# A change to a kernel

A Trainium2 kernel in Tile. Each change is traced through the code before it is run; then its result is given, and at the end why.

## The inputs

From the reference program:

~~~python
kernel_name = 'mk_macaron_d2_jaxref_r8_13ceb9'
~~~

The reference program's inputs, by name, type and shape:

~~~text
L0_attn_x: float32 [8, 256, 128]
L0_attn_w_qkv: float32 [384, 128]
L0_attn_b_qkv: float32 [384]
L0_attn_w_lepe: float32 [128, 1, 3]
L0_attn_b_lepe: float32 [128]
L0_ffn_router_w: float32 [64, 128]
L0_ffn_w_gate: float32 [64, 128, 96]
L0_ffn_w_up: float32 [64, 128, 96]
L0_ffn_w_down: float32 [64, 96, 128]
L0_ffn_ws_gate_up: float32 [128, 192]
L0_ffn_ws_down: float32 [96, 128]
L1_attn_Wq: float32 [128, 1024]
L1_attn_bq: float32 [1024]
L1_attn_Wk: float32 [128, 1024]
L1_attn_Wv: float32 [128, 1024]
L1_attn_Wproj: float32 [1024, 128]
L1_attn_bproj: float32 [128]
L1_attn_Wr: float32 [128, 160]
L1_attn_br: float32 [160]
L1_attn_b_nd: float32 [10, 128]
L1_ffn_Wg: float32 [128, 8]
L1_ffn_bg: float32 [8]
L1_ffn_W1: float32 [8, 128, 512]
L1_ffn_b1: float32 [8, 512]
L1_ffn_W2: float32 [8, 512, 128]
L1_ffn_b2: float32 [8, 128]
~~~

## The kernel

This version passes the check below. Parts that the changes do not touch are left out, as marked.

~~~python
import itertools
import math
from contextlib import ExitStack
import numpy as np
import concourse.bass as bass
import concourse.tile as tile
from concourse import mybir
from concourse._compat import with_exitstack
from concourse.masks import make_identity
F32 = mybir.dt.float32
I32 = mybir.dt.int32
AF = mybir.ActivationFunctionType
ALU = mybir.AluOpType
AX = mybir.AxisListType
PSUM = bass.MemoryType.PSUM
DRAM = bass.MemoryType.DRAM
P = 128
T = 2048
NT = T // P
C = 128
NB0 = 8
N0 = 256
# ... lines 23 to 31 left out
H1 = 16
DQ = 64
NR = 10
MAXLEN = 128
NEG = -1000000000.0
E1 = 8
# ... lines 38 to 40 left out
class Net:
    def __init__(self, ctx, tc, a, out):
# ... lines 43 to 45 left out
        self.const = ctx.enter_context(tc.tile_pool(name="const", bufs=1))
        const = self.const
        self.X = const.tile([P, NT, C], F32, name="X")
# ... lines 49 to 51 left out
        self.I = const.tile([P, P], F32, name="I")
        make_identity(nc, self.I)
        self.eps = const.tile([P, 1], F32, name="eps")
        nc.vector.memset(self.eps, 1e-5)
    def evac(self, i, out, in_):
        if i % 2:
            self.nc.scalar.copy(out, in_)
        else:
            self.nc.vector.tensor_copy(out, in_)
    def layernorm(self, pool, psum, tag, xnT, keep=None):
        nc = self.nc
        st = pool.tile([P, NT, 6], F32, name="ln_st")
        mv = pool.tile([P, NT, 2], F32, name="ln_mv")
        for c in range(NT):
            nc.vector.bn_stats(st[:, c, :], self.X[:, c, :])
        for c in range(NT):
            nc.vector.bn_aggr(mv[:, c, :], st[:, c, :])
        rs = pool.tile([P, NT], F32, name="ln_rs")
        nc.scalar.activation(rs, mv[:, :, 1], AF.Sqrt, bias=self.eps)
        nc.vector.reciprocal(rs, rs)
        for q in range(4):
            ps = psum.tile([P, 512], F32, tag=tag, name="ln_ps")
            for k in range(4):
                c = 4 * q + k
                xn = keep(c) if keep is not None else pool.tile([P, C], F32, name="ln_xn", bufs=4)
                nc.vector.tensor_scalar(
                    xn, self.X[:, c, :], mv[:, c, 0:1], rs[:, c : c + 1], ALU.subtract, ALU.mult
                )
                nc.tensor.transpose(ps[:, k * P : (k + 1) * P], xn, self.I)
            self.evac(q, xnT[:, q * 512 : (q + 1) * 512], ps)
# ... lines 82 to 129 left out
        w["same"] = pool.tile([P, 16], F32, name="w_same")
# ... lines 131 to 165 left out
    def _l0_ffn(self, s, rows, y8):
        nc, tc, w = self.nc, self.tc, self.w0
        big = s.enter_context(tc.tile_pool(name="f0_big", bufs=1))
        xnT = big.tile([P, T], F32, name="f0_xnT")
# ... lines 170 to 173 left out
        psx = s.enter_context(tc.tile_pool(name="f0_psx", bufs=2, space=PSUM))
        NS = E0 // 4
        def gathered(n):
            G = pool.tile([P, 2, XW], F32, name="G", bufs=8)
# ... lines 178 to 186 left out
        def turned(n, G):
            pt = psx.tile([P, 2, P], F32, tag="pt", name="ptx")
# ... lines 189 to 195 left out
            for u in range(2):
                r = slice(64 * u, 64 * u + 64)
                for k, t in enumerate((wc, to)):
                    at = C + k * E0 + 4 * n + u
# ... lines 200 to 217 left out
        def hidden_T(h):
            pt = psx.tile([F0, 2, P], F32, tag="pth", name="pth")
# ... lines 220 to 225 left out
            py = psx.tile([P, 2, C], F32, tag="py", name="py")
# ... lines 227 to 248 left out
        def shared(b):
# ... lines 250 to 259 left out
            ps = psx.tile([P, 2, C], F32, tag="py", name="psh")
# ... lines 261 to 270 left out
        for n in range(NS + 3):
# ... lines 272 to 282 left out
            if n >= 3:
                _, wc, to = turn.pop(n - 3)
# ... lines 285 to 287 left out
    def l0_lists(self, s, xnT, toki, rows):
        nc, tc, w = self.nc, self.tc, self.w0
        big = s.enter_context(tc.tile_pool(name="l0_big", bufs=1))
        pool = s.enter_context(tc.tile_pool(name="l0", bufs=2))
        out_rows = rows[0:T, :].rearrange("(c p) k -> p c k", p=P)
        st = big.tile([P, NT, 6], F32, name="st")
        mv = big.tile([P, NT, 2], F32, name="mv")
# ... lines 295 to 298 left out
        rs = big.tile([P, NT], F32, name="rs")
        nc.scalar.activation(rs, mv[:, :, 1], AF.Sqrt, bias=self.eps)
        nc.vector.reciprocal(rs, rs)
        nb = big.tile([P, NT], F32, name="nb")
        nc.vector.scalar_tensor_tensor(nb, mv[:, :, 0], -1.0, rs, ALU.mult, ALU.mult)
        upto = big.tile([P, NT, E0], F32, name="upto")
        psum = s.enter_context(tc.tile_pool(name="l0_ps", bufs=2, space=PSUM))
        acc = big.tile([P, 4, P], F32, name="acc")
        def quarter(q):
            cs = slice(4 * q, 4 * q + 4)
            full = [P, 4, E0]
            xg = pool.tile([P, 4, XW], F32, name="xg", bufs=3)
            pt = psum.tile([P, 512], F32, tag="pt", name="pt")
            for k in range(4):
                c = 4 * q + k
                nc.scalar.activation(
# ... lines 315 to 317 left out
                    bias=nb[:, c : c + 1],
                    scale=rs[:, c : c + 1],
# ... lines 320 to 324 left out
            pl = psum.tile(full, F32, tag="pg", name="pl")
# ... lines 326 to 331 left out
            pr = pool.tile(full, F32, name="pr", bufs=3)
# ... lines 333 to 372 left out
            at = pool.tile(full, F32, name="at")
# ... lines 374 to 413 left out
        pf = psum.tile([P, 512], F32, tag="pt", name="pf")
# ... lines 415 to 431 left out
    def _l0_attn(self, s, y8, y8_next, dr):
        nc, tc, w = self.nc, self.tc, self.w0
        big = s.enter_context(tc.tile_pool(name="a0_big", bufs=1))
        pool = s.enter_context(tc.tile_pool(name="a0", bufs=2))
        psum = s.enter_context(tc.tile_pool(name="a0_ps", bufs=1, space=PSUM))
        scale = 1.0 / math.sqrt(D0)
        def bank(name):
            return psum.tile([P, 512], F32, tag="ps", name=name, bufs=6)
        zero = big.tile([P, ZW], F32, name="zeros")
        nc.gpsimd.memset(zero, 0.0)
        neg = big.tile([P, P], F32, name="neg")
# ... lines 443 to 445 left out
        ys, lns, xns, xnT = {}, {}, {}, {}
# ... lines 447 to 455 left out
        def norm(b):
            st = pool.tile([P, 2, 6], F32, name="ln_st")
            mv = pool.tile([P, 2, 2], F32, name="ln_mv")
# ... lines 459 to 463 left out
            rs = pool.tile([P, 2], F32, name="ln_rs")
            nc.scalar.activation(rs, mv[:, :, 1], AF.Sqrt, bias=self.eps)
            lns[b] = mv, rs
        def normed(b):
            mv, rs = lns.pop(b)
            nc.vector.reciprocal(rs, rs)
            xs = self.X[:, 2 * b : 2 * b + 2, :]
            xn = pool.tile([P, 2, C], F32, name="ln_xn")
            for u in range(2):
                nc.vector.tensor_scalar(
                    xn[:, u, :], xs[:, u, :], mv[:, u, 0:1], rs[:, u : u + 1],
                    ALU.subtract, ALU.mult,
                )
            xns[b] = xn
        def normed_T(b):
            xn = xns.pop(b)
            ps = psum.tile([P, 512], F32, tag="pt", name="ln_ps")
            for u in range(2):
                nc.tensor.transpose(ps[:, u * P : (u + 1) * P], xn[:, u, :], self.I)
            xnT[b] = pool.tile([P, N0], F32, name="a0_xnT", bufs=3)
            nc.scalar.copy(xnT[b], ps[:, 0:N0])
        NQ, NV = 2, 3
# ... lines 486 to 496 left out
        def heads_T(qk, which, name):
            dst = pool.tile([P, 4, N0], F32, name=name)
            for u in range(2):
                pt = bank("pth")
# ... lines 501 to 511 left out
        def project(b):
            v1 = V1[b % NV]
            f = pool.tile([P, 2, 3 * C], F32, name="qkv", bufs=1)
            for u in range(2):
                pq = bank("pq")
# ... lines 517 to 528 left out
        def rotate(b):
            f, m = F.pop(b), M.pop(b)
            nc.vector.scalar_tensor_tensor(m, f[:, :, 0 : 2 * C], 0.0, m, ALU.max, ALU.add)
            mv = m.rearrange("p u (h i t) -> p u h i t", i=D0 // 2, t=2)
# ... lines 533 to 540 left out
        def place(b):
            qk, r = QK[b % NQ], Rs.pop(b)
# ... lines 543 to 546 left out
        def lepe(b):
            pv = psum.tile([P, 512], F32, tag="pt", name="pv")
# ... lines 549 to 559 left out
        def lepe_sum(b):
            le, vT = les[b]
            for k, off in ((0, 0), (2, 2)):
                nc.vector.scalar_tensor_tensor(
                    le, vT[:, off : off + N0], w["lepe"][:, k : k + 1], le, ALU.mult, ALU.add
                )
        def lepe_add(b):
            le, _ = les.pop(b)
            pl = psum.tile([P, 512], F32, tag="pt", name="pl")
            for u in range(2):
                nc.tensor.transpose(pl[:, u * P : (u + 1) * P], le[:, u * P : (u + 1) * P], self.I)
            xs = self.X[:, 2 * b : 2 * b + 2, :]
            nc.vector.tensor_tensor(
                xs, xs, pl[:, 0:N0].rearrange("p (u c) -> p u c", u=2), ALU.add
            )
        def products(first, second):
            todo, out = [], {}
            for jj in range(2):
                if first is not None:
                    b, i = first
                    h, jp = 2 * i + jj, i % 2
                    ps = out[0, jj] = bank("ps1").rearrange("p (u n) -> p u n", u=2)
                    todo.append((ps, i // 2, 2 * jp + jj, QTs[b], KTs[b], None))
                if second is not None:
                    b, i = second
                    jp = 1 - i % 2
                    ps = out[1, jj] = bank("ps2").rearrange("p (u n) -> p u n", u=2)
                    todo.append((ps, i // 2, 2 * jp + jj, KTs[b], QMs[b, i // 2], 0))
            for u in range(2):
                for ps, g, j, one, two, at in todo:
                    r = slice(32 * j, 32 * j + 32)
                    nc.tensor.matmul(
                        ps[:, u, :],
                        one[r, g, u * P : (u + 1) * P],
                        two[r, :] if at == 0 else two[r, g, :],
# ... lines 595 to 598 left out
        def largest(b, h, ps):
            nc.vector.tensor_reduce(
                QK[b % NQ][:, :, 0, h, D0], ps, AX.X, ALU.max, negate=True
            )
        def with_largest(b, g):
            qm = QMs[b, g] = pool.tile([P, N0], F32, name="QM", bufs=4)
            pt = psum.tile([P, 512], F32, tag="pt", name="ptm")
            for u in range(2):
                nc.tensor.transpose(
                    pt[:, u * P : (u + 1) * P],
                    QK[b % NQ][:, u, 0, 4 * g : 4 * g + 4, :].rearrange("p h i -> p (h i)"),
                    self.I,
                )
            nc.scalar.copy(qm, pt[:, 0:N0])
        def weighted(b, g, PT):
            v1 = V1[b % NV]
            if g % 2 == 0:
                self._po = psum.tile([P, 2, N0], F32, tag="pa", name="po")
                if g == 0:
                    OTs[b] = pool.tile([P, 4, N0], F32, name="OT", bufs=1)
# ... lines 619 to 628 left out
            if g % 2 == 1:
                self.evac(g // 2, OTs[b][:, g - 1 : g + 1, :], po)
        def finish(b):
            OT = OTs.pop(b)
            for u in range(2):
                pt = psum.tile([P, H0, 32], F32, tag=("pt", "pa")[u], name="ptb")
                for g in range(4):
                    nc.tensor.transpose(
                        pt[:, 4 * g : 4 * g + 4, :].rearrange("p h i -> p (h i)"),
                        OT[:, g, u * P : (u + 1) * P],
                        self.I,
                    )
                rc = pool.tile([P, H0], F32, name="rc")
                nc.vector.reciprocal(rc, pt[:, :, D0])
                at = pool.tile([P, C], F32, name="at")
                nc.vector.tensor_tensor(
                    at.rearrange("p (h d) -> p h d", d=D0),
                    pt[:, :, 0:D0],
                    rc.unsqueeze(2).to_broadcast([P, H0, D0]),
                    ALU.mult,
                )
                xs = self.X[:, 2 * b + u, :]
                nc.gpsimd.tensor_tensor(xs, xs, at, ALU.add)
        def ready(b, i):
# ... lines 653 to 658 left out
            elif i == 5:
                KTs[b + 1] = heads_T(QK[(b + 1) % NQ], 1, "KT")
            elif i == 6:
                QTs[b + 1] = heads_T(QK[(b + 1) % NQ], 0, "QT")
        for c in range(2):
            load(c)
        for b in range(2):
# ... lines 666 to 669 left out
            normed(b)
# ... lines 671 to 677 left out
        LAG = 4
        END = 8 * NB0
        PTs = {}
        for n in range(END + LAG + 5):
            b, i = n // 8, n % 8
            first = (b, i) if n < END else None
            m = n - LAG
            second = (m // 8, m % 8) if 0 <= m < END else None
            out = products(first, second)
            if second:
                b2, i2 = second
                if i2 % 2 == 0:
                    PTs[b2, i2 // 2] = pool.tile([P, 4, 2, N0], F32, name="PT", bufs=3)
            for jj in range(2):
                if first:
                    largest(b, 2 * i + jj, out[0, jj])
                if second:
                    j = 2 * (1 - i2 % 2) + jj
                    nc.scalar.activation(
                        PTs[b2, i2 // 2][:, j], out[1, jj], AF.Exp, scale=scale
# ... lines 698 to 701 left out
            k = n - LAG - 3
            if 0 <= k < END and k % 2 == 0:
                b3, g3 = k // 8, (k % 8) // 2
                weighted(b3, g3, PTs.pop((b3, g3)))
            k = n - LAG - 4
            if 0 <= k < END and k % 8 == 6:
                finish(k // 8)
            if first:
# ... lines 710 to 717 left out
                if b + 2 < NB0:
# ... lines 719 to 725 left out
                    elif i == 3:
                        normed(b + 2)
# ... lines 728 to 733 left out
    def load_l1(self, pool):
# ... lines 735 to 787 left out
        for key, src in (("q", "L1_attn_Wq"), ("k", "L1_attn_Wk"), ("v", "L1_attn_Wv")):
            w[key] = pool.tile([P, H1 * DQ], F32, name=f"w_{key}")
            nc.sync.dma_start(w[key], a[src])
        w["proj"] = pool.tile([P, H1 // 2, C], F32, name="w_proj")
        nc.scalar.dma_start(w["proj"], a["L1_attn_Wproj"].rearrange("(k p) c -> p k c", p=P))
        w["bq"] = pool.tile([P, H1 // 2], F32, name="w_bq")
# ... lines 794 to 796 left out
        w["r"] = pool.tile([P, H1, NR], F32, name="w_r")
        nc.scalar.dma_start(w["r"], a["L1_attn_Wr"].rearrange("c (h n) -> c h n", n=NR))
        w["rp"] = pool.tile([P, H1, 32], F32, name="w_rp")
# ... lines 800 to 805 left out
        for j in range(4):
            r = slice(32 * j, 32 * j + NR)
            nc.scalar.dma_start(w["bnd"][r, :], a["b_nd_r"])
            for g in range(4):
                at = (4 * (g % 2) + j) * NR
                nc.scalar.dma_start(
                    w["brp"][r, g : g + 1], a["br_t"][at : at + NR, g // 2 : g // 2 + 1]
                )
        self.w1 = w
# ... lines 815 to 824 stand in the diff
            nc.sync.dma_start(
                dr["x1"][e * T : (e + 1) * T].rearrange("(k p) x -> p k x", p=P),
                zero[:, 0:XR].unsqueeze(1).to_broadcast([P, T // P, XR]),
            )
            yield
# ... lines 830 to 836 stand in the diff
        X = self.X[:, c0 : c0 + G, :]
        if y8 is not None:
            y = pool.tile([P, G, K0, C], F32, name="y8g", bufs=2)
            nc.sync.dma_start(
                y, y8.rearrange("(c p k) d -> p c k d", p=P, k=K0)[:, c0 : c0 + G]
            )
            ps = psum.tile([P, G, C], F32, tag=ta, name="y8s")
            for k in range(K0):
                nc.tensor.matmul(ps, self.I, y[:, :, k, :], start=(k == 0), stop=(k == K0 - 1))
            nc.vector.tensor_tensor(X, X, ps, ALU.add)
        XS = pool.tile([P, G, XR], F32, name="XS")
        st = pool.tile([P, G, 6], F32, name="rt_st")
        mv = pool.tile([P, G, 2], F32, name="rt_mv")
        for g in range(G):
            nc.vector.bn_stats(st[:, g, :], X[:, g, :])
        for g in range(G):
            nc.vector.bn_aggr(mv[:, g, :], st[:, g, :])
        rs = pool.tile([P, G], F32, name="rt_rs")
        nc.scalar.activation(rs, mv[:, :, 1], AF.Sqrt, bias=self.eps)
        yield
        nc.vector.reciprocal(rs, rs)
        pt = psum.tile([P, 512], F32, tag=ta, name="rt_t")
        for g in range(G):
            xn = XS[:, g, 0:C]
            nc.vector.tensor_scalar(
                xn, X[:, g, :], mv[:, g, 0:1], rs[:, g : g + 1], ALU.subtract, ALU.mult
            )
            nc.tensor.transpose(pt[:, g * P : (g + 1) * P], xn, self.I)
# ... lines 865 to 871 stand in the diff
        nc.vector.tensor_tensor(pr, pl, w["bg"].unsqueeze(1).to_broadcast(full), ALU.add)
        m = pool.tile([P, G], F32, name="rt_m")
        nc.vector.tensor_reduce(m, pr, AX.X, ALU.max)
        nc.vector.tensor_tensor(pr, pr, m.unsqueeze(2).to_broadcast(full), ALU.subtract)
        nc.scalar.activation(pr, pr, AF.Exp)
        yield
        nc.vector.tensor_reduce(m, pr, AX.X, ALU.add)
        nc.vector.reciprocal(m, m)
        nc.vector.tensor_tensor(pr, pr, m.unsqueeze(2).to_broadcast(full), ALU.mult)
        sh = [P, G, E1, E1]
        gt = pool.tile(sh, F32, name="rt_gt", bufs=1)
        eq = pool.tile(sh, F32, name="rt_eq", bufs=1)
        other = pr.unsqueeze(2).to_broadcast(sh)
        own = pr.unsqueeze(3).to_broadcast(sh)
        nc.vector.tensor_tensor(gt, other, own, ALU.is_gt)
        nc.vector.tensor_tensor(eq, other, own, ALU.is_equal)
        nc.vector.tensor_tensor(eq, eq, w["low"].unsqueeze(1).to_broadcast(sh), ALU.mult)
        nc.vector.tensor_tensor(gt, gt, eq, ALU.add)
        rank = pool.tile(full, F32, name="rt_rank")
# ... lines 891 to 897 stand in the diff
            for h in range(g):
                nc.tensor.matmul(
                    pf[:, g, :], w["ones"], sel[:, h, :], start=(g == G and h == 0), stop=(h == g - 1)
                )
        wt = pool.tile(full, F32, name="rt_wt")
        nc.vector.tensor_tensor(wt, sel, pr, ALU.mult)
        nc.vector.tensor_reduce(m, wt, AX.X, ALU.add)
        nc.vector.tensor_scalar(m, m, 1e-9, 2.0, ALU.add, ALU.mult)
        nc.vector.reciprocal(m, m)
        wt = XS[:, :, C : C + E1]
        nc.vector.tensor_tensor(wt, sel, pr, ALU.mult)
        nc.vector.tensor_tensor(wt, wt, m.unsqueeze(2).to_broadcast(full), ALU.mult)
        nc.vector.tensor_tensor(
            XS[:, :, C + E1 : XR],
            rank,
            w["t2"][:, c0 : c0 + G].unsqueeze(2).to_broadcast(full),
# ... lines 914 to 916 left out
        nc.vector.tensor_tensor(
            to, pf[:, 0:G, :], self.taken.unsqueeze(1).to_broadcast(full), ALU.add
        )
        taken = self.const.tile([P, E1], F32, name="taken", bufs=2)
        nc.vector.tensor_tensor(taken, pf[:, G, :], self.taken, ALU.add)
        self.taken = taken
        yield
        nc.vector.tensor_tensor(to, to, w["row0"].unsqueeze(1).to_broadcast(full), ALU.add)
        one = pool.tile([P, G, 2, E1], F32, name="rt_one")
        for k in range(2):
            nc.vector.tensor_scalar(one[:, :, k, :], rank, float(k), None, ALU.is_equal)
        nc.vector.tensor_tensor(
            one, one, to.unsqueeze(2).to_broadcast([P, G, 2, E1]), ALU.mult
        )
        at = pool.tile([P, G, 2], F32, name="rt_at")
        nc.vector.tensor_reduce(at, one, AX.X, ALU.add)
        ati = pool.tile([P, G, 2], I32, name="rt_ati")
        nc.vector.tensor_copy(ati, at)
        for g in range(G):
            for k in range(2):
                i = nc.gpsimd.indirect_dma_start(
                    out=dr["x1"][:, :],
                    out_offset=bass.IndirectOffsetOnAxis(ap=ati[:, g, k : k + 1], axis=0),
                    in_=XS[:, g, :],
                    in_offset=None,
                    bounds_check=E1 * T - 1,
                    oob_is_err=False,
                )
                self.apart(i, "x1")
        pw = psum.tile([P, 512], F32, tag=ta, name="rt_w")
        for g in range(G):
            nc.tensor.transpose(pw[0:E1, g * P : (g + 1) * P], XS[:, g, C : C + E1], self.I)
# ... lines 949 to 955 stand in the diff
    def apart(self, inst, group):
        key = f"{group}{self.turn}"
        self.tc.declare_no_dep(inst.ins, group=key, reason="rows are distinct")
        self.tc.add_to_no_dep_group(key, inst.ins)
    def l1_experts(self, dr, out=None):
        with ExitStack() as s:
            self._l1_experts(s, dr, out)
    def _l1_experts(self, s, dr, out):
        nc, w = self.nc, self.w1
        big = s.enter_context(self.tc.tile_pool(name="e1_big", bufs=1))
        pool = s.enter_context(self.tc.tile_pool(name="e1", bufs=3))
        psum = s.enter_context(self.tc.tile_pool(name="e1_ps", bufs=2, space=PSUM))
# ... lines 968 to 971 left out
        nc.vector.tensor_tensor(
            nj, n.unsqueeze(2).to_broadcast(sh), w["tens"].unsqueeze(1).to_broadcast(sh), ALU.is_gt
        )
        nb = big.tile([P, E1], F32, name="nb")
        nc.vector.tensor_reduce(nb, nj, AX.X, ALU.add)
        ends = big.tile([P, E1], F32, name="ends")
        up = big.tile([P, E1, E1], F32, name="up")
        nc.vector.tensor_tensor(up, w["upto"], nb.unsqueeze(1).to_broadcast([P, E1, E1]), ALU.mult)
        nc.vector.tensor_reduce(ends, up, AX.X, ALU.add)
# ... lines 981 to 983 left out
        nc.vector.tensor_tensor(
            past[:, :, 1:],
            w["blk"].unsqueeze(2).to_broadcast(sh),
            ends.unsqueeze(1).to_broadcast(sh),
# ... lines 988 to 991 left out
        nc.vector.tensor_reduce(num[:, 0, :], past[:, :, 1:], AX.X, ALU.add)
        nc.vector.tensor_scalar(num[:, 0, :], num[:, 0, :], float(E1 - 1), None, ALU.min)
        nc.vector.tensor_tensor(tmp, past[:, :, 1:], nb.unsqueeze(1).to_broadcast(sh), ALU.mult)
        first = big.tile([P, NBLK], F32, name="first")
        nc.vector.tensor_reduce(first, tmp, AX.X, ALU.add)
        j = big.tile([P, NBLK], F32, name="j")
        nc.vector.tensor_tensor(j, w["blk"], first, ALU.subtract)
        nc.vector.tensor_scalar(j, j, float(P), None, ALU.mult)
        nc.vector.tensor_scalar(num[:, 2, :], num[:, 0, :], float(KF * C), None, ALU.mult)
        nc.vector.scalar_tensor_tensor(
            num[:, 1, :], num[:, 0, :], float(T), j, ALU.mult, ALU.add
# ... lines 1003 to 1008 left out
        nc.vector.tensor_tensor(tmp, is_, n.unsqueeze(1).to_broadcast(sh), ALU.mult)
        nc.vector.tensor_reduce(bad, tmp, AX.X, ALU.add)
        nc.vector.tensor_tensor(bad, bad, j, ALU.subtract)
        nc.vector.tensor_scalar(bad, bad, w["own"], 1.0e6, ALU.is_le, ALU.mult)
# ... lines 1013 to 1015 left out
        nc.vector.tensor_tensor(
            bt,
            is_.unsqueeze(2).to_broadcast(sh),
            w["b1"].rearrange("p e k -> p k e").unsqueeze(1).to_broadcast(sh),
            ALU.mult,
        )
        nc.vector.tensor_reduce(b1, bt, AX.X, ALU.add)
        def numbers(which, engine, i, k, top):
            _, vals = nc.values_load_multi_w_load_instructions(
# ... lines 1025 to 1031 left out
        SP, PE = mybir.EngineType.SP, mybir.EngineType.PE
        STEP = 8
        es, rs, ws = {}, {}, {}
        def fetch(i):
            if i % STEP == 0:
                k = min(STEP, NBLK - i)
                es.update(zip(range(i, i + k), numbers(0, SP, i, k, E1 - 1)))
                rs.update(zip(range(i, i + k), numbers(1, SP, i, k, E1 * T - P)))
            xb = pool.tile([P, XR], F32, name="xb", bufs=4)
            nc.sync.dma_start(xb, dr["x1"][bass.ds(rs[i], P), :])
            w1 = pool.tile([P, FF], F32, name="w1b", bufs=4)
            nc.sync.dma_start(
                w1, self.a["L1_ffn_W1"][bass.ds(es[i], 1)].rearrange("e p f -> p (e f)")
            )
            return xb, w1
        def turned(i, xb):
            pt = psum.tile([P, P], F32, tag="pt", name="e_t")
            nc.tensor.transpose(pt, xb[:, 0:C], self.I)
            xT = pool.tile([P, P], F32, name="e_xT")
            nc.scalar.copy(xT, pt)
            own = pool.tile([P, 2, E1], F32, name="e_own")
            nc.vector.tensor_tensor(
                own,
                xb[:, C:XR].rearrange("p (k e) -> p k e", k=2),
                is_[:, i, :].unsqueeze(1).to_broadcast([P, 2, E1]),
                ALU.mult,
            )
            wv = pool.tile([P, 2], F32, name="e_wv", bufs=6)
            nc.vector.tensor_reduce(wv, own, AX.X, ALU.add)
# ... lines 1061 to 1063 left out
        def hidden(i, xT, w1):
            h = pool.tile([P, KF, P], F32, name="e_h")
            for half in range(2):
                ph = psum.tile([P, 2, P], F32, tag=f"ph{half}", name="e_ph")
# ... lines 1068 to 1072 left out
                for kk in range(2):
                    k = 2 * half + kk
                    bias = b1[:, i, k : k + 1]
                    if half:
                        nc.vector.tensor_scalar(h[:, k, :], ph[:, kk, :], bias, 0.0, ALU.add, ALU.max)
                    else:
                        nc.scalar.activation(h[:, k, :], ph[:, kk, :], AF.Relu, bias=bias)
            return h
        def second(i, h, wv, to):
# ... lines 1082 to 1084 left out
            py = psum.tile([P, C], F32, tag="py", name="e_py")
            for k in range(KF):
                nc.tensor.matmul(
                    py,
                    h[:, k, :],
                    w["2"][:, k * C :][:, bass.ds(ws[i], C)],
# ... lines 1091 to 1094 left out
            nc.vector.tensor_scalar(y, py, wv[:, 0:1], None, ALU.mult)
            i = nc.gpsimd.indirect_dma_start(
                out=dr["y1"][:, :],
                out_offset=bass.IndirectOffsetOnAxis(ap=to, axis=0),
# ... lines 1099 to 1106 left out
        last = None
        for i in range(NBLK + 1):
# ... lines 1109 to 1112 left out
            if i < NBLK:
                xT, wv, to = tr.pop(i)
                h = hidden(i, xT, got.pop(i)[1])
            if last is not None:
                second(*last)
            last = (i, h, wv, to)
        ys = dr["y1"].rearrange("(c p k) d -> p c k d", p=P, k=2)
        for q in range(4):
            cs = slice(4 * q, 4 * q + 4)
            yb = big.tile([P, 4, 2, C], F32, name="yb", bufs=2)
            nc.sync.dma_start(yb, ys[:, cs])
            for k in range(2):
                nc.vector.tensor_tensor(self.X[:, cs, :], self.X[:, cs, :], yb[:, :, k, :], ALU.add)
            if out is not None:
                nc.scalar.dma_start(out[:, cs, :], self.X[:, cs, :])
        self.turn += 1
    def l1_ffn_route(self, dr, y8):
        with ExitStack() as s:
# ... lines 1131 to 1137 stand in the diff
    @staticmethod
    def in_turn(groups):
        for n in range(len(groups) + 8):
            for i, g in enumerate(groups):
                if i <= n:
                    next(g, None)
    def l1_attn(self, dr):
        with ExitStack() as s:
            self._l1_attn(s, dr)
    def _l1_attn(self, s, dr):
        nc, tc, w = self.nc, self.tc, self.w1
        gdram = dr["bias"]
        big = s.enter_context(tc.tile_pool(name="a1_big", bufs=1))
# ... lines 1151 to 1162 stand in the diff
                            pr[32 * j : 32 * j + 32, i, :],
                            w["rp"][:, 4 * (2 * k + i) + j, :],
                            xnT[:, b * N0 : (b + 1) * N0],
                            start=True,
                            stop=True,
                        )
                gs = slice(2 * k, 2 * k + 2)
                nc.vector.tensor_tensor(
                    RT[:, gs, :], pr, w["brp"][:, gs].unsqueeze(2).to_broadcast([P, 2, N0]), ALU.add
                )
# ... lines 1173 to 1183 stand in the diff
                        stop=True,
# ... lines 1185 to 1203 stand in the diff
                )
            return EX
        def queries(n):
            b, q = n // NQ, n % NQ
            xs = xnT[:, b * N0 : (b + 1) * N0]
# ... lines 1209 to 1215 stand in the diff
                        pq[:, i, :], w[key][:, hc * P : (hc + 1) * P], xs, start=True, stop=True
                    )
                if key == "k":
                    nc.scalar.copy(dst, pq)
                else:
                    for i in range(2):
                        hc = 2 * q + i
                        nc.vector.tensor_scalar(
                            dst[:, i, :], pq[:, i, :], w["bq"][:, hc : hc + 1], 0.125, ALU.add, ALU.mult
                        )
                out.append(dst)
            return out
        Vs = {}
        def values(n):
            b, u, m = n // 4, (n % 4) // 2, n % 2
# ... lines 1231 to 1267 stand in the diff
                        ALU.add,
                        ALU.min,
                        nm[:, i, k : k + 1],
                    )
                    nc.scalar.activation(
                        L[:, i, cut],
                        L[:, i, cut],
                        AF.Exp,
                        bias=nm[:, i, k : k + 1],
                        scale=-1.0,
                        accum_out=sm[:, i, k : k + 1],
                    )
            for h in range(2):
                nc.vector.reciprocal(sm[:, 2 * h : 2 * h + 2, :], sm[:, 2 * h : 2 * h + 2, :])
                for i in (2 * h, 2 * h + 1):
                    for k, cut in enumerate(cuts):
                        eng = nc.vector if i % 2 else nc.gpsimd
                        eng.tensor_scalar(
                            L[:, i, cut], L[:, i, cut], sm[:, i, k : k + 1], None, ALU.mult
                        )
            return L
        def turned(i, L, PT):
            pt = psum.tile([P, 512], F32, tag="pt", name="pt1")
            for k in range(3):
                nc.tensor.transpose(
                    pt[:, k * P : (k + 1) * P], L[:, i, k * P : (k + 1) * P], self.I
                )
            self.evac(i, PT[:, i, :], pt[:, 0 : 3 * P])
        def weighted(n, PT, AT):
# ... lines 1297 to 1303 stand in the diff
                    nc.tensor.matmul(
                        pa[64 * u : 64 * u + 64, :],
                        V[:, 0, h * DQ : (h + 1) * DQ],
                        PT[:, 2 * i + u, 0:N0],
                        start=True,
                        stop=False,
                    )
                for u in range(2):
                    h = 2 * hc + u
                    nc.tensor.matmul(
                        pa[64 * u : 64 * u + 64, P:N0],
                        V[:, 1, h * DQ : (h + 1) * DQ],
                        PT[:, 2 * i + u, N0 : 3 * P],
                        start=False,
                        stop=True,
# ... lines 1319 to 1325 stand in the diff
                        pj[:, u, :],
                        AT[:, hc, u * P : (u + 1) * P],
                        w["proj"][:, hc, :],
                        start=(hc == 0),
                        stop=(hc == H1 // 2 - 1),
                    )
            xs = self.X[:, 2 * b : 2 * b + 2, :]
            o = pool.tile([P, 2, C], F32, name="o1")
            nc.vector.tensor_tensor(
                o, pj, w["bproj"].unsqueeze(1).to_broadcast([P, 2, C]), ALU.add
# ... lines 1336 to 1389 stand in the diff
            for r in routes:
                next(r, None)
@with_exitstack
def kernel_body(ctx: ExitStack, tc: tile.TileContext, a, out):
    nc = tc.nc
    net = Net(ctx, tc, a, out)
    dram = ctx.enter_context(tc.tile_pool(name="dram", bufs=1, space=DRAM))
# ... lines 1397 to 1403 stand in the diff
        "y1": dram.tile([2 * T, C], F32, name="y1"),
    }
    y8 = [dram.tile([K0 * T, C], F32, name=f"y8{k}") for k in range(2)]
    with ExitStack() as s:
        pool = s.enter_context(tc.tile_pool(name="w0", bufs=1))
        net.load_l0(pool)
        none = net.const.tile([1, XW], F32, name="none")
        nc.vector.memset(none, 0.0)
# ... lines 1412 to 1414 left out
        for _ in itertools.chain(itertools.islice(experts, 2), net.clear(y8[0], net.w0["zero"]), experts):
            pass
        net.l0_ffn(rows, y8[0])
        net.l0_attn(y8[0], y8[1], dr)
        net.l0_ffn(rows, y8[1])
    with ExitStack() as s:
        net.load_l1(s.enter_context(tc.tile_pool(name="w1", bufs=1)))
        net.l1_begin(net.const)
        net.l1_ffn_route(dr, y8[1])
        net.l1_experts(dr)
        net.l1_attn(dr)
        net.l1_experts(dr, out.rearrange("b (u p) c -> p (b u) c", p=P))
# ... lines 1427 to 1432 left out
def _rope_tables():
    div = np.exp(np.arange(0, D0, 2, dtype=np.float32) * np.float32(-np.log(10000.0) / D0))
    ang = np.arange(N0, dtype=np.float32)[:, None] * div.astype(np.float32)
    t = np.stack([np.cos(ang), np.sin(ang)]).astype(np.float32)
    return t.reshape(2, 2, P, D0 // 2).transpose(2, 0, 1, 3)
def kernel(**inputs):
    import concourse.bacc as _bacc
    from concourse.bass_utils import run_bass_kernel_spmd as _run
    inputs = {k: np.asarray(v) for k, v in inputs.items()}
# ... lines 1442 to 1445 left out
    arrays["bq_t"] = inputs["L1_attn_bq"].reshape(H1 // 2, P).T
# ... lines 1447 to 1451 left out
    for name, v in arrays.items():
# ... lines 1453 to 1457 left out
    out = nc.dram_tensor("out_0", (NB0, N0, C), F32, kind="ExternalOutput").ap()
# ... lines 1459 to 1462 left out
~~~

## The check

Each version is built for the chip and then run in the instruction-level simulator with its race detector on. The run must end, and the outputs must be finite and agree with the reference within bounds. A version can fail by a data race, a semaphore race, a deadlock, NaN or inf, wrong values, a read of memory that it has not written, or a refusal by the build. The simulator fills memory that was never written with NaN and refuses most reads of bytes that still belong to an earlier tile. Tile gives a tile its slot at its first write; tiles of one tag take their slots in the order in which the code first writes them, while other ready work may be reordered; a deadlock over slots is found when the kernel is built. The race detector takes semaphore waits and drains, with what follows from them, as order. Queue order serves between TensorE's matmuls and transposes, except in the row-tile case below; on another engine it does not order a compute instruction's write after an earlier compute instruction's read, whatever the distance. It also counts as data races, when nothing orders them, two engines on one PSUM bank and 32-partition quadrant, reads included; two matmuls from different row tiles of one tiling mode into one bank and quadrant; and two Pool instructions in which different Q7 cores both read or both write the same 16 partitions, the cores being counted from each operand's start partition. A wait on an engine's compute instruction covers its earlier compute instructions. Most reads of SBUF or PSUM bytes last written under another tensor's name are refused, padding included.

## Change 1, to the kernel above

~~~diff
--- before.py
+++ after.py
@@ -815,10 +815,10 @@
     def l1_fill(self, dr, neg, zero):
         nc = self.nc
         for row in dr["bias"]:
-            for t in row:
+            for t in itertools.chain(*row):
                 nc.sync.dma_start(
-                    bass.AP(t.tensor, t.offset, [[2 * P, P], [2 * P * P, H1], [1, P]]),
-                    neg.unsqueeze(1).to_broadcast([P, H1, P]),
+                    bass.AP(t.tensor, t.offset, [[2 * P, P], [2 * P * P, 4], [1, P]]),
+                    neg.unsqueeze(1).to_broadcast([P, 4, P]),
                 )
                 yield
         for e in range(E1):
@@ -830,7 +830,7 @@
     def l1_begin(self, pool):
         self.taken = pool.tile([P, E1], F32, name="taken", bufs=2)
         self.nc.vector.memset(self.taken, 0.0)
-    def l1_route(self, cs, pool, psum, ta, tb, dr, y8=None):
+    def l1_route(self, cs, pool, psum, ta, tb, dr, y8=None, nb=3):
         nc, tc, w = self.nc, self.tc, self.w1
         G, c0 = len(cs), cs[0]
         full = [P, G, E1]
@@ -865,7 +865,7 @@
         xT = pool.tile([P, G * P], F32, name="rt_xT")
         nc.scalar.copy(xT, pt[:, 0 : G * P])
         yield
-        pl = psum.tile([P, G, E1], F32, tag=tb, name="rt_l")
+        pl = psum.tile([P, G, E1], F32, tag=tb, name="rt_l", bufs=nb)
         for g in range(G):
             nc.tensor.matmul(pl[:, g, :], xT[:, g * P : (g + 1) * P], w["g"], start=True, stop=True)
         pr = pool.tile(full, F32, name="rt_pr")
@@ -891,7 +891,7 @@
         nc.vector.tensor_reduce(rank, gt, AX.X, ALU.add)
         sel = pool.tile(full, F32, name="rt_sel")
         nc.vector.tensor_scalar(sel, rank, 1.5, None, ALU.is_lt)
-        pf = psum.tile([P, G + 1, E1], F32, tag=tb, name="rt_f")
+        pf = psum.tile([P, G + 1, E1], F32, tag=tb, name="rt_f", bufs=nb)
         for g in range(G + 1):
             if g < G:
                 nc.tensor.matmul(pf[:, g, :], w["less"], sel[:, g, :], start=True, stop=(g == 0))
@@ -949,7 +949,7 @@
         wT = pool.tile([E1, G * P], F32, name="rt_wT")
         nc.scalar.copy(wT, pw[0:E1, 0 : G * P])
         yield
-        pb = psum.tile([P, G, C], F32, tag=tb, name="rt_b")
+        pb = psum.tile([P, G, C], F32, tag=tb, name="rt_b", bufs=nb)
         for g in range(G):
             nc.tensor.matmul(pb[:, g, :], wT[:, g * P : (g + 1) * P], w["b2"], start=True, stop=True)
         nc.vector.tensor_tensor(X, X, pb, ALU.add)
@@ -1131,7 +1131,7 @@
             pool = s.enter_context(self.tc.tile_pool(name="r1", bufs=4))
             psum = s.enter_context(self.tc.tile_pool(name="r1_ps", bufs=4, space=PSUM))
             groups = [
-                self.l1_route(range(4 * q, 4 * q + 4), pool, psum, "a", "b", dr, y8)
+                self.l1_route(range(4 * q, 4 * q + 4), pool, psum, "a", "b", dr, y8, 4)
                 for q in range(4)
             ]
             self.in_turn(groups)
@@ -1151,12 +1151,32 @@
         pool = s.enter_context(tc.tile_pool(name="a1", bufs=2))
         psum = s.enter_context(tc.tile_pool(name="a1_ps", bufs=2, space=PSUM))
         xnT = big.tile([P, T], F32, name="a1_xnT")
-        self.layernorm(pool, psum, "pt", xnT)
         NQ = H1 // 4
+        def normed(q):
+            X = self.X[:, 4 * q : 4 * q + 4, :]
+            st = pool.tile([P, 4, 6], F32, name="ln_st")
+            mv = pool.tile([P, 4, 2], F32, name="ln_mv")
+            for k in range(4):
+                nc.vector.bn_stats(st[:, k, :], X[:, k, :])
+            for k in range(4):
+                nc.vector.bn_aggr(mv[:, k, :], st[:, k, :])
+            rs = pool.tile([P, 4], F32, name="ln_rs")
+            nc.scalar.activation(rs, mv[:, :, 1], AF.Sqrt, bias=self.eps)
+            nc.vector.reciprocal(rs, rs)
+            nb = pool.tile([P, 4], F32, name="ln_nb")
+            nc.vector.scalar_tensor_tensor(nb, mv[:, :, 0], -1.0, rs, ALU.mult, ALU.mult)
+            ps = psum.tile([P, 512], F32, tag="pt", name="ln_ps")
+            for k in range(4):
+                xn = pool.tile([P, C], F32, name="ln_xn", bufs=4)
+                nc.scalar.activation(
+                    xn, X[:, k, :], AF.Identity, bias=nb[:, k : k + 1], scale=rs[:, k : k + 1]
+                )
+                nc.tensor.transpose(ps[:, k * P : (k + 1) * P], xn, self.I)
+            self.evac(0, xnT[:, q * 512 : (q + 1) * 512], ps)
         def distances(b):
             RT = pool.tile([P, NQ, N0], F32, name="RT", bufs=1)
             for k in range(NQ // 2):
-                pr = psum.tile([P, 2, N0], F32, tag="pa", name="pr")
+                pr = psum.tile([P, 2, N0], F32, tag="pa", name="pr", bufs=3)
                 for i in range(2):
                     for j in range(4):
                         nc.tensor.matmul(
@@ -1173,11 +1193,14 @@
             return RT
         def biases(b, u, RT):
             ES = pool.tile([P, H1, P], F32, name="ES", bufs=1)
-            pg = [psum.tile([P, 2, 512], F32, tag="ps", name="pg") for _ in range(2)]
+            pg = [
+                psum.tile([P, 512], F32, tag=t, name="pg", bufs=n)
+                for t, n in (("ps", 3), ("ps", 3), ("pa", 3), ("pt", 2))
+            ]
             for g in range(NQ):
                 for j in range(4):
                     nc.tensor.matmul(
-                        pg[j // 2][:, j % 2, g * P : (g + 1) * P],
+                        pg[j][:, g * P : (g + 1) * P],
                         RT[32 * j : 32 * j + 32, g, u * P : (u + 1) * P],
                         w["bnd"][32 * j : 32 * j + 32, :],
                         start=True,
@@ -1185,19 +1208,19 @@
                     )
             ESv = ES.rearrange("p (g j) d -> p j g d", j=4)
             for j in range(4):
-                self.evac(
-                    j, ESv[:, j], pg[j // 2][:, j % 2, :].rearrange("p (g d) -> p g d", g=NQ)
-                )
-            t = gdram[b % 2][u]
-            nc.sync.dma_start(
-                bass.AP(t.tensor, t.offset + P, [[2 * P, P], [2 * P * P, H1], [1, P]]), ES
-            )
+                self.evac(j, ESv[:, j], pg[j].rearrange("p (g d) -> p g d", g=NQ))
+            for g in range(NQ):
+                t = gdram[b % 2][u][g]
+                nc.sync.dma_start(
+                    bass.AP(t.tensor, t.offset + P, [[2 * P, P], [2 * P * P, 4], [1, P]]),
+                    ES[:, 4 * g : 4 * g + 4, :],
+                )
         def by_key(n):
             b, q = n // NQ, n % NQ
             EX = pool.tile([P, 4, 3 * P], F32, name="EX", bufs=6)
             for u, cut in ((0, slice(0, P)), (1, slice(P, 3 * P))):
-                t = gdram[b % 2][u]
-                at = t.offset + 4 * q * 2 * P * P + (2 - u) * P - 1
+                t = gdram[b % 2][u][q]
+                at = t.offset + (2 - u) * P - 1
                 nc.sync.dma_start(
                     EX[:, :, cut],
                     bass.AP(t.tensor, at, [[2 * P - 1, P], [2 * P * P, 4], [1, (1 + u) * P]]),
@@ -1209,7 +1232,7 @@
             out = []
             for key in ("q", "k"):
                 dst = pool.tile([P, 2, N0], F32, name=key.upper() + "T1")
-                pq = psum.tile([P, 2, N0], F32, tag="pa", name="pq1")
+                pq = psum.tile([P, 2, N0], F32, tag="pa", name="pq1", bufs=3)
                 for i in range(2):
                     hc = 2 * q + i
                     nc.tensor.matmul(
@@ -1231,37 +1254,39 @@
             if n % 4 == 0:
                 Vs[b] = pool.tile([P, 2, H1 * DQ], F32, name="V1")
             at = b * N0 + u * P
-            pv = psum.tile([P, 512], F32, tag="pa", name="pv1")
+            pv = psum.tile([P, 512], F32, tag="pa", name="pv1", bufs=3)
             nc.tensor.matmul(
                 pv, xnT[:, at : at + P], w["v"][:, m * 512 : (m + 1) * 512], start=True, stop=True
             )
             self.evac(1, Vs[b][:, u, m * 512 : (m + 1) * 512], pv)
+        places = {
+            (0, 0): (1, 256), (1, 0): (2, 256), (2, 0): (1, 384), (3, 0): (2, 384),
+            (0, 1): (0, 0), (3, 1): (1, 0), (1, 1): (0, 256), (2, 1): (2, 0),
+        }
         def scores(QT, KT):
-            out = []
-            for i in range(2):
-                ps = psum.tile([P, 2, 512], F32, tag="ps", name="ps_s")
-                for lo, hi, q, kn in ((0, P, 0, P), (P, 3 * P, P, N0)):
-                    for u in range(2):
-                        r = slice(64 * u, 64 * u + 64)
-                        nc.tensor.matmul(
-                            ps[:, u, lo:hi],
-                            QT[r, i, q : q + P],
-                            KT[r, i, 0:kn],
-                            start=True,
-                            stop=True,
-                        )
-                out.append(ps)
+            banks = [psum.tile([P, 512], F32, tag="ps", name="ps_s", bufs=3) for _ in range(3)]
+            out = {}
+            for (h, k), (bank, at) in places.items():
+                i, r = h // 2, slice(64 * (h % 2), 64 * (h % 2) + 64)
+                out[h, k] = banks[bank][:, at : at + P * (1 + k)]
+                nc.tensor.matmul(
+                    out[h, k],
+                    QT[r, i, k * P : (k + 1) * P],
+                    KT[r, i, 0 : P * (1 + k)],
+                    start=True,
+                    stop=True,
+                )
             return out
         cuts = (slice(0, P), slice(P, 3 * P))
         def softmax(pss, EX):
-            L = pool.tile([P, 4, 3 * P], F32, name="L")
+            L = pool.tile([P, 4, 3 * P], F32, name="L", bufs=3)
             nm = pool.tile([P, 4, 2], F32, name="nm")
             sm = pool.tile([P, 4, 2], F32, name="sm")
             for i in range(4):
                 for k, cut in enumerate(cuts):
                     nc.vector.tensor_tensor_reduce(
                         L[:, i, cut],
-                        pss[i // 2][:, i % 2, cut],
+                        pss[i, k],
                         EX[:, i, cut],
                         -1.0,
                         3.0e38,
@@ -1297,7 +1322,7 @@
             b, q = n // NQ, n % NQ
             V = Vs[b]
             for i in range(2):
-                pa = psum.tile([P, N0], F32, tag="pa", name="pa1")
+                pa = psum.tile([P, N0], F32, tag="pa", name="pa1", bufs=3)
                 hc = 2 * q + i
                 for u in range(2):
                     h = 2 * hc + u
@@ -1319,7 +1344,7 @@
                     )
                 nc.scalar.copy(AT[:, hc, :], pa)
         def output(b, AT):
-            pj = psum.tile([P, 2, C], F32, tag="pa", name="pj")
+            pj = psum.tile([P, 2, C], F32, tag="pa", name="pj", bufs=3)
             for u in range(2):
                 for hc in range(H1 // 2):
                     nc.tensor.matmul(
@@ -1336,54 +1361,57 @@
             )
             nc.gpsimd.tensor_tensor(xs, xs, o, ALU.add)
         AHEAD = 5
+        LAG = 2
         N = NQ * NB0
-        RT = None
-        for b in range(2):
-            RT = distances(b)
-            for u in range(2):
-                biases(b, u, RT)
-        EXs = {n: by_key(n) for n in range(AHEAD)}
-        for n in range(4):
-            values(n)
-        qk = queries(0)
-        last = None
+        for q in range(4):
+            normed(q)
+            if q == 0:
+                for b in range(2):
+                    RT = distances(b)
+                    for u in range(2):
+                        biases(b, u, RT)
+                EXs = {n: by_key(n) for n in range(AHEAD)}
+                qk = queries(0)
+                for n in range(2):
+                    values(n)
+        Ls = {}
         AT = None
         self.l1_begin(self.const)
         routes = []
-        for n in range(N + 1):
+        for n in range(N + LAG):
             b, q = n // NQ, n % NQ
+            m = n - LAG
             if n < N:
                 pss = scores(*qk)
                 if n + AHEAD < N:
                     EXs[n + AHEAD] = by_key(n + AHEAD)
-                L = softmax(pss, EXs.pop(n))
-                if n + 1 < N:
-                    qk = queries(n + 1)
-            if last is not None:
+            if m >= 0:
+                last = Ls.pop(m)
                 PT = pool.tile([P, 4, 3 * P], F32, name="PT1")
                 for i in range(2):
                     turned(i, last, PT)
-            if n + NQ < N:
-                values(n + NQ)
-            if last is not None:
+            if n < N:
+                Ls[n] = softmax(pss, EXs.pop(n))
+                if n + 1 < N:
+                    qk = queries(n + 1)
+            if m >= 0:
                 for i in range(2, 4):
                     turned(i, last, PT)
+            if n + 2 < N:
+                values(n + 2)
             if b + 2 < NB0:
                 if q == 0:
                     RT = distances(b + 2)
                 elif q < 3:
                     biases(b + 2, q - 1, RT)
-            if last is not None:
-                m = n - 1
+            if m >= 0:
                 if m % NQ == 0:
                     AT = pool.tile([P, H1 // 2, N0], F32, name="AT", bufs=1)
                 weighted(m, PT, AT)
                 if m % NQ == NQ - 1:
+                    c = 2 * (m // NQ)
                     output(m // NQ, AT)
-                    routes.append(
-                        self.l1_route(range(2 * b - 2, 2 * b), pool, psum, "pt", "pa", dr)
-                    )
-            last = L if n < N else None
+                    routes.append(self.l1_route(range(c, c + 2), pool, psum, "pt", "pa", dr))
             for r in routes:
                 next(r, None)
         for _ in range(8):
@@ -1397,7 +1425,10 @@
     rows = dram.tile([T + 1, XW], F32, name="rows")
     dr = {
         "bias": [
-            [dram.tile([H1 * P, 2 * P], F32, name=f"bias{k}{u}") for u in range(2)]
+            [
+                [dram.tile([4 * P, 2 * P], F32, name=f"bias{k}{u}{q}") for q in range(H1 // 4)]
+                for u in range(2)
+            ]
             for k in range(2)
         ],
         "x1": dram.tile([E1 * T, XR], F32, name="x1"),
~~~

### Trace

1. Hunks in order.
- `l1_fill`: fills 16 DRAM tiles of 4 heads each instead of 4 tiles of 16; more yields.
- `l1_route`: parameter `nb`; `pl`, `pf`, `pb` get `bufs=nb` on tag `tb`.
- `l1_ffn_route`: passes `nb=4`.
- `_l1_attn`: `layernorm` replaced by `normed(q)`; tiles `ln_st`, `ln_mv`, `ln_rs`, `ln_nb`, `ln_xn`, PSUM tag "pt".
- Tag "pa" gets `bufs=3` in `distances`, `queries`, `values`, `weighted`, `output`.
- `biases`: four one-bank tiles on tags "ps", "ps", "pa", "pt"; four DMAs out of `ES`.
- `by_key`: reads tile `[q]`, head offset dropped.
- `scores`: three one-bank "ps" tiles; eight products placed by `places`.
- `softmax`: `L` has `bufs=3`; reads `pss[i, k]`.
- Main loop: `LAG = 2`, `values(n + 2)`, route range from `m`.
- `tile_macaron_kernel`: `dr["bias"]` nested three deep, tiles `[4 * P, 2 * P]`.

2. PSUM space. Pool `a1_ps`: "ps" 3 slots of `[P, 512]` fp32, one 2 KiB bank each; "pa" 3 slots, largest 2 KiB; "pt" 2 slots. 3 + 3 + 2 = 8 banks, exactly the 8 there are. Pool `r1_ps`: "a" 4, "b" 4 by `nb=4`, also 8. Inside attention the route uses `tb="pa"` with `nb=3`, equal to every other "pa" tile. The total fits.

3. `places` by hand. `r = slice(64 * (h % 2), ...)` selects SBUF partitions 0-63 for even `h` and 64-127 for odd `h`, for both `QT` and `KT`. K is 64 and the output covers 128 partitions, so all four quadrants. Issue order:
- (0,0): rows 0-63, bank 1, columns 256-383
- (1,0): rows 64-127, bank 2, columns 256-383
- (2,0): rows 0-63, bank 1, columns 384-511
- (3,0): rows 64-127, bank 2, columns 384-511
- (0,1): rows 0-63, bank 0, columns 0-255
- (3,1): rows 64-127, bank 1, columns 0-255
- (1,1): rows 64-127, bank 0, columns 256-511
- (2,1): rows 0-63, bank 2, columns 0-255

Columns are disjoint and fill each bank: 8 products, 4·128 + 4·256 = 1536 = 3·512. Each has `start=True, stop=True`, so clearing a bank's written-bits harms no open group.

4. Do two row tiles meet in one bank? Bank 0 takes (0,1) from rows 0-63 and (1,1) from rows 64-127. Bank 1 takes (0,0), (2,0) from rows 0-63 and (3,1) from rows 64-127. Bank 2 takes (1,0), (3,0) from rows 64-127 and (2,1) from rows 0-63. All eight have K = 64 and M = 128, one tiling mode. The removed code wrote `ps[:, u, lo:hi]` with `r` following `u`, and `[P, 2, 512]` put each `u` in a bank of its own, so each bank saw one row tile. The Trainium skill, page "PSUM — Partial Sum Buffer", states that different row tiles cannot use one bank at the same time, that software has to synchronize them, and that such writes into one bank and quadrant raise the collision error.

5. Does anything order those pairs? The eight matmuls stand back to back in `for (h, k), (bank, at) in places.items()`. None reads what another writes, and their columns are disjoint. The waits in the burst are on `QT` and `KT` (written by VectorE and ScalarE in `queries`) and on the release of a "ps" slot at each tile's first write. The waits on the release of a slot are on users of earlier tiles. None of them is on a matmul of this burst. For bank 1, (2,0) is third and (3,1) is sixth, with two matmuls between them. The check takes queue order between TensorE instructions as order except across row tiles, and distance is not among what it accepts. The pair (2,0)/(3,1) writes bank 1 on all quadrants from different row tiles with only queue order between. This is the listed race, and it arises at `n = 0`. (0,1)/(1,1) and (3,0)/(2,1) repeat it.

6. `biases`. `pg[j]` takes row tile `32 * j` alone, and the four tiles are live together, so each row tile has its own bank. Slots: two of three "ps", one "pa", one "pt". At trip `n = 1` the three score tiles are released by the `tensor_tensor_reduce` reads in `softmax`, issued earlier in the trip, so `pg[0]` and `pg[1]` wait on work that does not need them. Each `pg[j]` is read by one engine through `evac(j, ...)`.

7. DRAM bias. Fill pattern: highest element 127·256 + 3·32768 + 127 = 130943, inside 512·256 = 131072. The `biases` write at `offset + P` ends at 131071. `by_key`, u = 0: start 255, step 255, 128 elements; row p covers columns 255−p to 382−p counted from its start, so it runs into the next row's left half. The highest is 255 + 127·255 + 98304 + 127 = 131071. u = 1: 127 + 32385 + 98304 + 255 = 131071. Both stay in bounds. Left halves come from `l1_fill`, right halves from `biases`, under the same tile name. The code that advances the `l1_fill` generator is left out; it now needs 16 + 8 = 24 steps instead of 12.

8. Bias reuse. `by_key(n + 5)` for batch 1 is issued at the prologue (n = 4) and trips 0-2 (5, 6, 7). `biases(2, 0)` at trip 1 overwrites parity 0, whose reads `by_key(0..3)` came in the prologue. Batch 2 is first read by `by_key(8)` at trip 3, after `biases(2, 1)` at trip 2. `biases(3, 0)` at trip 5 follows `by_key(7)`. Order holds throughout.

9. `normed`. The prologue at `q == 0` needs `xnT` columns 0-511, which `normed(0)` wrote. `Identity` with `scale=rs`, `bias=nb` gives x·rs − mean·rs, the former value up to rounding. `ln_nb` is written before the activation reads it.

10. Lagged tiles. `L` of trip n is written while `L[n-1]` waits and `L[n-2]` is still being turned: three live, `bufs=3`. `values(k)` runs at trip k − 2, so batch 0 is complete at trip 1, before `weighted(0)` at trip 2. `V1` of batch 2 is first written at trip 6; batch 0's last read, `weighted(3)`, is at trip 5, so two slots suffice. The last `values(31)` is at trip 29, the last `weighted(31)` at trip 33, with route range 14-15. `EX`: at trip 0 `by_key(5)` makes six live against `bufs=6`. `L` grows by one slot, 4·384·4 = 6144 bytes per partition; the total cannot be formed from the printed lines.

11. Weighing. PSUM space, slot rotation, DRAM bounds and the lagged indices close. The SBUF total and the driver of `l1_fill` are unseen and carry no verdict. The fault that holds on every schedule is in `scores`: each of the three banks receives matmuls from both 64-row tiles with queue order only. The run is expected to stop at the first `scores` call with a data race on a PSUM bank.

Verdict before the run: it fails with a data race (chance of passing: 14 in 100).

### Result

The version failed with a data race.

~~~text
PsumBankConflict: PSUM bank conflict (core 0): PE WRITE(ps_s_7784) and the earlier PE WRITE(ps_s_7784) both use PSUM bank 7, partitions 0-31, and nothing orders them: the earlier instruction is PE instruction #2367 and engine PE is only synchronized with PE instructions through #2359. PSUM collision: two Tensor Engine matmuls from different row tiles (stationary operands at SBUF partitions 0 and 64, tiling mode 64x128) write the same PSUM bank quadrant (partitions 0-127 and 0-127) without ordering. The PE array runs different row tiles of one tiling mode concurrently; on trn2 this is NRT error 1004 (PSUM_COLLISION) at 4 or more fp32 columns per matmul and silently wrong sums at 1-2 columns.
Prior Instruction I-7788 :  PE Matmult out=[dt.float32@ps_s_7784_set+384:[[512, 128], [1, 128]]] in=[dt.float32@KT1_7682_set+256:[[512, 64], [1, 128]], dt.float32@QT1_7676_set+256:[[512, 64], [1, 128]]] start_tensor_calc=True stop_tensor_calc=True tile_size=(64, 128) tile_position=(0, 0) 
Current Instruction I-7791 :  PE Matmult out=[dt.float32@ps_s_7784_set:[[512, 128], [1, 256]]] in=[dt.float32@KT1_7682_set+33024:[[512, 64], [1, 256]], dt.float32@QT1_7676_set+33152:[[512, 64], [1, 128]]] start_tensor_calc=True stop_tensor_calc=True tile_size=(64, 128) tile_position=(64, 0)  update:S[PE_49]+=3
~~~

## Trying a fix

Steps 4 and 5 found it: I-7788 (#2367, offset 384, position (0, 0)) is (2,0); I-7791 (offset 0, width 256, position (64, 0)) is (3,1). Both write `banks[1]`, bank 7. Each row tile needs its own banks; a "pa" tile supplies the fourth.

~~~diff
--- before.py
+++ after.py
@@ -1262,8 +1262,9 @@
         places = {
             (0, 0): (1, 256), (1, 0): (2, 256), (2, 0): (1, 384), (3, 0): (2, 384),
-            (0, 1): (0, 0), (3, 1): (1, 0), (1, 1): (0, 256), (2, 1): (2, 0),
+            (0, 1): (0, 0), (3, 1): (2, 0), (1, 1): (3, 0), (2, 1): (1, 0),
         }
         def scores(QT, KT):
             banks = [psum.tile([P, 512], F32, tag="ps", name="ps_s", bufs=3) for _ in range(3)]
+            banks.append(psum.tile([P, 512], F32, tag="pa", name="ps_p", bufs=3))
             out = {}
             for (h, k), (bank, at) in places.items():
~~~

Banks 0 and 1 now receive only even heads, banks 2 and 3 only odd heads, in disjoint columns. PSUM stays at 3 + 3 + 2 = 8 banks. The added "pa" tile is read by `softmax` before `queries` asks for that tag, and earlier "pa" tiles have their readers earlier in the code, so no slot cycle appears. The left-out `l1_fill` driver and a fault hidden behind this first stop remain the risks. Chance of passing: 84 in 100.

The patched version passed the check.

The run confirms that giving each row tile its own banks removes the collision, and that a fourth "ps_p" bank on tag "pa" fits without a slot deadlock; the patched version was not run on a chip. It cures the fault, for the unreported pairs too. It gives up the packing into three full banks: columns 256-511 of banks 0 and 3 stay unused, and `scores` holds one of three "pa" slots until `softmax` has read it.

## Why change 1 failed

The rule is given in the message and in the Trainium skill, page "PSUM — Partial Sum Buffer": matmuls from different row tiles of one tiling mode may not share a bank and quadrant unless software synchronizes them. Before the change, `ps[:, u, lo:hi]` and `r` followed the same `u`, so no order between row tiles was needed.

On a chip (not run): the page reports error 1004 when such writes overlap at 4 or more columns. Matmuls stand between the conflicting ones (two for the reported pair, one for (0,1)/(1,1)), and whether they prevent the overlap was not tested, so harm is possible but unsettled.

The trace in hindsight. Steps 4 and 5 decided it, and they hold: they listed both row tiles in each bank and named the reported pair, third and sixth in issue order.

The trip `n = 0` is likely; the message does not name it. The further pairs, (0,1)/(1,1) and (3,0)/(2,1) of step 5 and also (0,0)/(3,1) and (1,0)/(2,1), are the same fault and not reported. Steps 7 and 10 left the driver of `l1_fill` and the SBUF total open on left-out lines. The build of the failing version, which went through before the run, settles the SBUF total. The patched version leaves the fill as change 1 made it and passes, so the left-out driver gives no fault that the check finds.

To carry over. When matmul outputs are repacked into fewer PSUM banks, list for each bank the start partition of the operands of every matmul that writes it. Two row tiles of one tiling mode in one bank and quadrant need a semaphore wait or a drain between them, or separate banks; disjoint columns and distance in the queue do not count as order.
